# A change to a kernel

A Trainium2 kernel in raw Bass. Each change is traced through the code before it is run; then its result is given, and at the end why.

## The kernel

This version passes the check below. Parts that the changes do not touch are left out, as marked.

~~~python
import concourse.bass as bass
from concourse import mybir
import numpy as np
from collections import namedtuple
from contextlib import ExitStack, contextmanager
F32 = mybir.dt.float32
I32 = mybir.dt.int32
ALU = mybir.AluOpType
ACT = mybir.ActivationFunctionType
AX = mybir.AxisListType
MAX_OVER_PARTITIONS = bass.bass_isa.ReduceOp.max
P = 128
F = 128
# ... lines 14 to 17 left out
R = 8
T = 8
STACK = P // 32
GE = T * P
RING = 8
HALF = 4
# ... lines 24 to 29 stand in the diff
EPS = 1e-5
SOFTMAX_EPS = 1e-16
SLOPE = 0.2
SPREAD = 20.0
BIG = 3.0e38
Shapes = namedtuple("Shapes", "N E NT NP NW NG NB NBATCH BN units")
Unit = namedtuple("Unit", "u first tiles after at")
def shapes_of(n, e):
    nb = 7
    nbatch = n // (P * nb) + 1
    nbatch += 1 - nbatch % 2
    nt = nbatch * nb
    ng = -(-e // (GE * HALF)) * HALF
    return Shapes(n, e, nt, nt * P, nt * P + P, ng, nb, nbatch, nb * P, units_of(n, e, nt, ng))
def units_of(n, e, nt, ng):
# ... lines 45 to 49 left out
    units, first, at = [], 0, -APART
    for u, m in enumerate(sizes):
        end = (first + m) * P
        after = ng - 1 if end >= n else min(ng - 1, -(-(end + SLACK) * e // (n * GE)) - 1)
        at = max(after, at + APART)
# ... lines 55 to 59 left out
    for unit in sh.units:
        need[unit.after + 1:] = (unit.first + unit.tiles) * P
    return need
def wait(eng, sem, value):
    if isinstance(value, int) and value <= 0:
        return
    eng.wait_ge(sem, value)
# ... lines 67 to 70 left out
def sweep(eng, sh, stages):
    def at(n, parity):
        for fn, lag in stages:
# ... lines 74 to 82 left out
    if max(lag for _, lag in stages) == 1:
# ... lines 84 to 86 left out
        self.nc, self.ctx, self.sh, self.ins, self.out = nc, ctx, sh, ins, out
        self.phases = 0
        def sb(name, shape, dt=F32):
            return ctx.enter_context(nc.sbuf_tensor(name, shape, dt))
        self.x = sb("x_nodes", [P, sh.NT, F])
        self.acc = sb("acc_t", [P, 2, sh.NW])
# ... lines 93 to 96 left out
        self.reld = sb("reld_all", [P, sh.NG, T])
        self.adc = sb("adc", [P, sh.NT, 2 * H])
        self.att = sb("att", [P, sh.NT, 2 * H])
        self.degree = sb("degree", [P, sh.NT])
        self.ident = sb("ident", [P, P])
        self.iota_row = sb("iota_row", [P, P])
        self.iota_col = sb("iota_col", [P, 1])
        self.ones_row = sb("ones_row", [1, P])
# ... lines 105 to 120 left out
def phase(net, names, *rings):
# ... lines 122 to 131 left out
    with ExitStack() as ctx:
        def sb(name, shape, dt=F32):
            return ctx.enter_context(nc.sbuf_tensor(name + tag, shape, dt))
        def ps(name, shape):
            return ctx.enter_context(nc.psum_tensor(name + tag, shape, F32))
        scope = namedtuple("Scope", ["sb", "ps", "block"] + list(sems))
        with nc.Block() as block:
            yield scope(sb, ps, block, **sems)
    nc.clear_and_free_semaphores(handles)
    nc.all_engine_barrier()
def tiled(ap, n, width):
# ... lines 143 to 193 stand in the diff
             "checked", "check_copied", "check_turned", "index_in", "index_done", "index_out",
             "flag_max", "flag_row"]
    with phase(net, names) as s:
# ... lines 197 to 324 left out
        def _(pool):
            pool.wait_ge(s.flag_max, 1)
            nc.gpsimd.partition_all_reduce(worst_all[:, :], worst[:, 0:1], P, MAX_OVER_PARTITIONS).then_inc(s.flag_row, 1)
# ... lines 328 to 342 left out
    nc, sh = net.nc, net.sh
# ... lines 344 to 353 left out
    def copy(i, k):
        nc.scalar.wait_ge(s.x_turned, i + 1)
        wait(nc.scalar, s.product, i - 1)
        nc.scalar.copy(xt[:, k, :, :], px[k][:, 0:sh.NB, :]).then_inc(s.xt_ready, 1)
    return stage, turn, copy
def gat_tables(net, layer, keep_self):
    nc, sh = net.nc, net.sh
# ... lines 361 to 363 left out
        xb = s.sb("xb", [P, 2, sh.NB, F])
        xt = s.sb("xt", [P, 2, sh.NB, P])
        tab = s.sb("tab", [P, 2, sh.NB, TAB])
        most = s.sb("most", [P, 2 * H])
        most_all = s.sb("most_all", [P, 2 * H])
        spread_all = s.sb("spread_all", [1, H + 1])
        work = s.sb("work", [P, sh.NT, H])
        zeros = s.sb("zeros", [P, 2 * H])
        px = [s.ps(f"px{k}", [P, 8, P]) for k in range(2)]
# ... lines 373 to 376 left out
        stage, turn, copy = turn_nodes(net, s, xb, xt, px)
        @s.block.scalar
        def _(act):
            def keep(i, k):
                act.wait_ge(s.tab_done, i + 1)
                nc.scalar.copy(net.h_self[:, bass.ds(i * sh.NB, sh.NB), :], tab[:, k, :, 0:F]).then_inc(s.kept, 1)
            sweep(act, sh, [(copy, 0)] + ([(keep, 1)] if keep_self else []))
        @s.block.tensor
        def _(pe):
            def multiply(i, k):
                pe.wait_ge(s.xt_ready, i + 1)
                for q, half in enumerate(halves(sh)):
                    wait(pe, s.evacuated, 2 * i - 1 + q)
                    for t in range(half.start, half.stop):
                        last = nc.tensor.matmul(ph[:, t, 0:TAB], xt[:, k, t, :], w[:, :], start=True, stop=True)
                    last.then_inc(s.half_product, 1)
                pe.drain().then_inc(s.product, 1)
            sweep(pe, sh, [(turn, 0), (multiply, 1)])
# ... lines 395 to 425 left out
        def _(pool):
            sweep(pool, sh, [(stage, 0)])
            nc.gpsimd.memset(net.acc[:, 0, :], 0.0)
            nc.gpsimd.memset(net.acc[:, 1, :], 0.0)
            pool.wait_ge(s.bound, 1)
            nc.gpsimd.partition_all_reduce(most_all[:, :], most[:, :], P, MAX_OVER_PARTITIONS).then_inc(s.bound_all, 1)
# ... lines 432 to 445 left out
def segment_max(net, keep_self):
    nc, sh, a = net.nc, net.sh, net.ins
    names = ["started", "loaded", "gathered", "spread_over", "head_done", "c_done", "c_stored", "sp_passed",
             "pool_passed", "dve_passed"]
    with phase(net, names) as s:
# ... lines 451 to 456 left out
        most = s.sb("most", [P, sh.NT, H])
        work = s.sb("work", [P, sh.NT, H])
# ... lines 459 to 501 left out
        def _(dve):
            def body():
                nc.vector.memset(most[:, :, :], -BIG)
                dve.drain()
                with dve.Fori(0, sh.NG) as g:
                    dve.wait_ge(s.loaded, (g + 1) * 32)
                    for h in range(H):
                        dve.wait_ge(s.spread_over, g * H + h + 1)
                        dve.sem_inc(s.dve_passed, 1)
# ... lines 511 to 532 left out
def lags_of(first, count):
    return [first + i for i in range(count)]
def run_units(sh, step, pieces):
    for fn, lag in pieces:
        for unit in sh.units:
            if unit.at + lag == step:
                fn(unit)
def drive(sh, stages, pieces):
    most = max([lag for _, lag in stages] + [lag for _, lag in pieces] + [0])
    for step in range(max(sh.NG, sh.units[-1].at + 1) + most):
        for stage, lag in stages:
# ... lines 544 to 549 stand in the diff
            fn(unit)
def slow_visits(eng, sh, each_group, each_window):
    with eng.Fori(0, sh.NG) as g:
        if each_group is not None:
            each_group(g)
        if each_window is not None:
            with eng.Fori(0, sh.NT) as k:
                each_window(g * sh.NT + k, k)
# ... lines 558 to 570 left out
def tiles_of(unit):
    return slice(unit.first, unit.first + unit.tiles)
def unit_moments(nc, six, buf, m):
    for t in range(m):
        nc.vector.bn_stats(six[:, t, :], buf[:, t, :])
def variances(nc, six, work, m):
    dve = nc.vector
    mean2, apart, square, var = (work[:, k, 0:m] for k in range(4))
# ... lines 579 to 589 left out
def refine(nc, scale, shift, work, m):
    dve = nc.vector
    mean2, square, var = work[:, 0, 0:m], work[:, 2, 0:m], work[:, 3, 0:m]
    dve.tensor_tensor(square, scale[:, 0:m], scale[:, 0:m], ALU.mult)
    dve.drain()
    dve.scalar_tensor_tensor(square, square, -0.5, var, ALU.mult, ALU.mult)
    dve.drain()
    dve.scalar_tensor_tensor(scale[:, 0:m], square, 1.5, scale[:, 0:m], ALU.add, ALU.mult)
    dve.drain()
    dve.scalar_tensor_tensor(shift[:, 0:m], mean2, -0.5, scale[:, 0:m], ALU.mult, ALU.mult)
def gat_pass(net, layer):
    nc, sh, a = net.nc, net.sh, net.ins
    last = layer == 1
# ... lines 603 to 606 left out
    with phase(net, names, ["gathered"], RING, ["operands_in", "hot_stored"], HALF) as s:
        idx = s.sb("idx", [P, T], I32)
        dsts = s.sb("dsts", [P, T], I32)
        reld = s.sb("reld", [P, T])
        rows = s.sb("rows", [P, RING, T, TAB])
        hot = s.sb("hot", [P, HALF, T, P])
# ... lines 613 to 617 left out
        sums = s.sb("sums", [P, 2, SUMS])
        six = s.sb("six", [P, UNIT, 6])
        work = s.sb("work", [P, 4, UNIT])
        scale = s.sb("scale", [P, UNIT])
        shift = s.sb("shift", [P, UNIT])
# ... lines 623 to 625 left out
            vec = s.sb("vec", [P, 3, F])
# ... lines 627 to 633 left out
            xt = s.sb("xt", [P, UNIT, P])
            tab = s.sb("tab", [P, 2, UNIT, HID])
        p_adc = [s.ps(f"p_adc{k}", [P, T, 64]) for k in range(2)]
        p_sum = s.ps("p_sum", [P, 512])
# ... lines 638 to 641 left out
        p_iota, p_vec = p_keep[:, 0, :], p_keep[:, 1:4, :]
# ... lines 643 to 807 left out
            def outer_factors(unit):
                dve.wait_ge(s.rooted, 2 * unit.u + 2)
                refine(nc, scale, shift, work, unit.tiles)
                dve.drain().then_inc(s.factors, 1)
# ... lines 812 to 888 left out
            def root(unit):
                act.wait_ge(s.variance, (2 if last else 1) * unit.u + 1)
                nc.scalar.activation(scale[:, 0:unit.tiles], work[:, 2, 0:unit.tiles], ACT.Sqrt).then_inc(s.rooted, 1)
            def inner_normalise(unit):
                act.wait_ge(s.factors, 2 * unit.u + 1)
                for t in range(unit.tiles):
                    end = nc.scalar.activation(o[:, t, :], o[:, t, :], ACT.Identity, scale=scale[:, t:t + 1], bias=shift[:, t:t + 1])
                end.then_inc(s.inner_normed, 1)
            def outer_root(unit):
                act.wait_ge(s.variance, 2 * unit.u + 2)
                nc.scalar.activation(scale[:, 0:unit.tiles], work[:, 2, 0:unit.tiles], ACT.Sqrt).then_inc(s.rooted, 1)
            def normalise(unit):
                act.wait_ge(s.factors, 2 * unit.u + 2 if last else unit.u + 1)
                for t in range(unit.tiles):
                    tile = net.x[:, unit.first + t, :]
                    end = nc.scalar.activation(tile, tile, ACT.Identity, scale=scale[:, t:t + 1], bias=shift[:, t:t + 1])
                end.then_inc(s.normed, 1)
            def copy_x(unit):
                act.wait_ge(s.x_turned, unit.u + 1)
                nc.scalar.copy(xt[:, 0:unit.tiles, :], pa[:, 0:unit.tiles, :]).then_inc(s.xt_ready, 1)
# ... lines 909 to 957 left out
            def turn_x(unit):
                pe.wait_ge(s.normed, unit.u + 1)
                for t in range(unit.tiles):
                    end = nc.tensor.transpose(pa[:, t, :], net.x[:, unit.first + t, :], net.ident[:, :])
                end.then_inc(s.x_turned, 1)
            def multiply(unit):
                pe.wait_ge(s.xt_ready, unit.u + 1)
                for t in range(unit.tiles):
                    end = nc.tensor.matmul(ph[t // 2][:, t % 2, :], xt[:, t, :], w1x[:, :], start=True, stop=True)
                end.then_inc(s.node_product, 1)
# ... lines 968 to 979 left out
            def pieces(fast):
                rest = [] if last else [(turn_x, 6), (multiply, 7)]
                return [(lambda unit: turn_sums(unit, fast), 3)] + rest
# ... lines 983 to 991 left out
def rel_pass(net):
    nc, sh, a = net.nc, net.sh, net.ins
# ... lines 994 to 996 left out
    with phase(net, names, ["gathered"], RING) as s:
        idx = s.sb("idx", [P, T], I32)
        dsts = s.sb("dsts", [P, T], I32)
        reld = s.sb("reld", [P, T])
        rows = s.sb("rows", [P, RING, T, F])
        hot = s.sb("hot", [P, HALF, T, P])
        lw = s.sb("lw", [P, F])
        six = s.sb("six", [P, UNIT, 6])
        work = s.sb("work", [P, 4, UNIT])
        scale = s.sb("scale", [P, UNIT])
        shift = s.sb("shift", [P, UNIT])
        xt = s.sb("xt", [P, UNIT, P])
        new_xt = s.sb("new_xt", [P, UNIT, P])
        tab = s.sb("tab", [P, 2, UNIT, TAB])
        most = s.sb("most", [P, 2 * H])
# ... lines 1012 to 1015 left out
        p_sum = [s.ps(f"p_sum{k}", [P, 512]) for k in range(2)]
        p_iota = s.ps("p_iota", [P, P])
        px = s.ps("px", [P, UNIT, P])
        pu = s.ps("pu", [P, UNIT, P])
# ... lines 1020 to 1146 left out
        def _(act):
            def copy_x(unit):
                act.wait_ge(s.x_turned, unit.u + 1)
                wait(act, s.node_product, unit.u)
                nc.scalar.copy(xt[:, 0:unit.tiles, :], px[:, 0:unit.tiles, :]).then_inc(s.xt_ready, 1)
            def root(unit):
                act.wait_ge(s.variance, unit.u + 1)
                nc.scalar.activation(scale[:, 0:unit.tiles], work[:, 2, 0:unit.tiles], ACT.Sqrt).then_inc(s.rooted, 1)
            def normalise(unit):
                act.wait_ge(s.factors, unit.u + 1)
                for t in range(unit.tiles):
                    tile = net.x[:, unit.first + t, :]
                    end = nc.scalar.activation(tile, tile, ACT.Identity, scale=scale[:, t:t + 1], bias=shift[:, t:t + 1])
                end.then_inc(s.normed, 1)
# ... lines 1161 to 1167 left out
            pieces = [(copy_x, 2), (root, 4), (normalise, 5), (copy_new, 6), (keep, 8)]
# ... lines 1169 to 1175 left out
        def _(pe):
            def add_up(n):
# ... lines 1178 to 1180 left out
                for t in range(T):
                    end = nc.tensor.matmul(p_sum[n % 2][:, 0:P], rows[:, n % RING, t, :], hot[:, n % HALF, t, :], start=(t == 0), stop=(t == T - 1))
                end.then_inc(s.summed, 1)
            def turn_x(unit):
                wait(pe, s.new_ready, unit.u)
                for t in range(unit.tiles):
                    end = nc.tensor.transpose(px[:, t, :], net.x[:, unit.first + t, :], net.ident[:, :])
                end.then_inc(s.x_turned, 1)
            def multiply(unit, fast):
                pe.wait_ge(s.added, unit.after + 1 if fast else sh.NG * sh.NT)
                pe.wait_ge(s.xt_ready, unit.u + 1)
                wait(pe, s.variance, unit.u)
                for t in range(unit.tiles):
                    cols = slice((unit.first + t) * P, (unit.first + t + 1) * P)
                    nc.tensor.matmul(pu[:, t, :], net.acc[:, 0, cols], net.ident[:, :], start=True, stop=False)
                    end = nc.tensor.matmul(pu[:, t, :], xt[:, t, :], lw[:, :], start=False, stop=True)
                end.then_inc(s.node_product, 1)
            def turn_new(unit):
                pe.wait_ge(s.normed, unit.u + 1)
                for t in range(unit.tiles):
                    end = nc.tensor.transpose(px[:, t, :], net.x[:, unit.first + t, :], net.ident[:, :])
                end.then_inc(s.new_turned, 1)
            def tables(unit):
                pe.wait_ge(s.new_ready, unit.u + 1)
                wait(pe, s.tab_done, unit.u)
                for t in range(unit.tiles):
                    end = nc.tensor.matmul(ph[t // 2][:, t % 2, 0:TAB], new_xt[:, t, :], net.gat_w[1][:, :], start=True, stop=True)
                end.then_inc(s.tab_product, 1)
            def slow_window(v, k):
                pe.wait_ge(s.onehot, v + 1)
                for t in range(T):
                    end = nc.tensor.matmul(p_sum[0][:, 0:P], rows[:, 0, t, :], hot[:, 0, t, :], start=(t == 0), stop=(t == T - 1))
                end.then_inc(s.summed, 1)
            def pieces(fast):
                return [(turn_x, 2), (lambda unit: multiply(unit, fast), 3), (turn_new, 6), (tables, 7)]
            def fast():
                drive(sh, [(add_up, 0)], pieces(True))
            def slow():
                slow_visits(pe, sh, None, slow_window)
                drive_units(sh, pieces(False))
            pe.wait_ge(s.always, 1)
            pe.wait_ge(s.weights_in, 16)
            pick(pe, net, fast, slow)
# ... lines 1224 to 1230 stand in the diff
        reld = s.sb("reld", [P, T])
        rows = s.sb("rows", [P, RING, T, HID])
        hot = s.sb("hot", [P, HALF, T, P])
        eat = s.sb("eat", [P, HALF, T // STACK, P])
        w1e = s.sb("w1e", [P, STACK, HID])
        w1em = s.sb("w1em", [P, 1])
# ... lines 1237 to 1247 stand in the diff
            def load(n):
                half = n % HALF
                wait(sp, s.edge_product, 2 * (n - HALF + 1))
                sp.dma_start(eat[:, half, :, :], a["edge_t"][n:n + 1, :, :, :].rearrange("g k h e -> k (g h) e")).then_inc(s.operands_in[half], 16)
            def load_hot(n):
                half = n % HALF
                wait(sp, s.summed, n - HALF + 1)
                sp.dma_start(hot[:, half, :, :].rearrange("p t e -> p (t e)"), net.hot_table[n:n + 1, :, :].rearrange("g p e -> p (g e)")).then_inc(s.hot_in[half], 16)
            def load_slow(g):
                sp.dma_start(idx[:, :], a["src_cols"][bass.ds(g, 1), :, :].rearrange("g p t -> p (g t)")).then_inc(s.index_in, 16)
                sp.dma_start(dsts[:, :], a["dst_cols"][bass.ds(g, 1), :, :].rearrange("g p t -> p (g t)")).then_inc(s.index_in, 16)
                sp.dma_start(eat[:, 0, :, :], a["edge_t"][bass.ds(g, 1), :, :, :].rearrange("g k h e -> k (g h) e")).then_inc(s.index_in, 16)
                sp.wait_ge(s.added, (g + 1) * sh.NT)
                sp.sem_inc(s.sp_passed, 1)
            sp.wait_ge(s.w1e_zero, 1)
            for j in range(STACK):
# ... lines 1264 to 1273 stand in the diff
            def gather(n):
                wait(pool, s.summed, n - RING + 1)
                for t in range(T):
# ... lines 1277 to 1280 left out
            def gather_slow(g):
                pool.wait_ge(s.index_in, (g + 1) * 48)
                pool.sem_inc(s.pool_passed, 1)
# ... lines 1284 to 1294 left out
        def _(dve):
            def add_product(slot, done):
                for half in range(2):
                    dve.wait_ge(s.edge_product, done + half + 1)
                    tt = slice(half * T // 2, (half + 1) * T // 2)
                    nc.vector.tensor_tensor(rows[:, slot, tt, :], rows[:, slot, tt, :], p_pre[half][:, :, :], ALU.add).then_inc(s.pre, 1)
            def affine(slot):
                nc.vector.reciprocal(stats[:, slot, 1, :], stats[:, slot, 0, :])
                dve.drain()
                for t in range(T):
                    nc.vector.scalar_tensor_tensor(rows[:, slot, t, :], rows[:, slot, t, :], stats[:, slot, 1, t:t + 1], p_affine[:, 0, :], ALU.mult, ALU.mult)
                dve.drain()
                nc.vector.tensor_tensor(rows[:, slot, :, :], rows[:, slot, :, :], over_tiles(p_affine[:, 1, :], T, HID), ALU.add).then_inc(s.scaled, 1)
            def pre(n):
                dve.wait_ge(s.gathered[n % RING], (n // RING + 1) * 16 * T)
                add_product(n % RING, 2 * n)
            def scale(n):
                dve.wait_ge(s.deviation, n + 1)
                affine(n % RING)
            def add(n):
                first = window(dve, net, n)
                dve.wait_ge(s.summed, n + 1)
                part = net.acc[:, :, bass.ds(first, P)]
                nc.vector.tensor_tensor(part, part, p_sum[n % 2][:, :, :], ALU.add)
                dve.drain().then_inc(s.added, 1)
            def slow_group(g):
                dve.wait_ge(s.index_in, (g + 1) * 48)
                dve.wait_ge(s.gathered[0], (g + 1) * 16 * T)
                add_product(0, 2 * g)
                dve.wait_ge(s.deviation, g + 1)
                affine(0)
            def slow_window(v, k):
                nc.vector.tensor_scalar(reld[:, :], dsts[:, :], net.slow_base[:, bass.ds(k, 1)], None, ALU.subtract)
                dve.drain()
                nc.vector.tensor_tensor(hot[:, 0, :, :], tiled(reld[:, :], T, P), over_tiles(p_iota[:, :], T, P), ALU.is_equal)
                dve.drain().then_inc(s.onehot, 1)
                dve.wait_ge(s.summed, v + 1)
# ... lines 1332 to 1337 stand in the diff
            dve.drain().then_inc(s.w1e_zero, 1)
            dve.wait_ge(s.weights_in, 16 * (STACK + 2))
            nc.vector.tensor_copy(p_affine[:, 0, :], gamma[:, :])
            nc.vector.tensor_copy(p_affine[:, 1, :], beta[:, :])
            for j in range(STACK):
# ... lines 1343 to 1346 left out
                nc.vector.tensor_scalar(mean, mean, -1.0 / HID, None, ALU.mult)
                dve.drain()
                nc.vector.tensor_scalar(block, block, mean, None, ALU.add)
# ... lines 1350 to 1358 stand in the diff
            def squares(slot, done):
                for t in range(T):
                    if t % (T // 2) == 0:
                        act.wait_ge(s.pre, done + t // (T // 2) + 1)
                    nc.scalar.activation(junk[:, t, :], rows[:, slot, t, :], ACT.Square, accum_out=stats[:, slot, 0, t:t + 1])
                act.drain()
                nc.scalar.activation(stats[:, slot, 0, :], stats[:, slot, 0, :], ACT.Sqrt, scale=1.0 / HID, bias=eps[:, 0:1]).then_inc(s.deviation, 1)
            def square(n):
                wait(act, s.scaled, n - RING + 1)
                squares(n % RING, 2 * n)
            def gelu(n):
                act.wait_ge(s.scaled, n + 1)
                nc.scalar.activation(rows[:, n % RING, :, :], rows[:, n % RING, :, :], ACT.Gelu).then_inc(s.hidden, 1)
            def slow_group(g):
                squares(0, 2 * g)
# ... lines 1374 to 1383 stand in the diff
            def products(ring, half):
                for j in range(T // 2):
                    end = nc.tensor.matmul(p_pre[half][:, j, :], eat[:, ring, half, :], w1e[:, j, :], start=True, stop=True)
                end.then_inc(s.edge_product, 1)
            def edges(n):
                pe.wait_ge(s.operands_in[n % HALF], (n // HALF + 1) * 16)
                for half in range(2):
                    wait(pe, s.pre, 2 * n - 1 + half)
                    products(n % HALF, half)
            def add_up(n):
                k, half = n % 2, n % HALF
                pe.wait_ge(s.hidden, n + 1)
                pe.wait_ge(s.hot_in[half], (n // HALF + 1) * 16)
                wait(pe, s.added, n - 1)
                for b in range(2):
# ... lines 1399 to 1404 stand in the diff
                    products(0, half)
                pe.wait_ge(s.hidden, g + 1)
                pe.sem_inc(s.pe_passed, 1)
            def slow_window(v, k):
                pe.wait_ge(s.onehot, v + 1)
                for b in range(2):
                    for t in range(T):
# ... lines 1412 to 1539 stand in the diff
             "bias_product", "bias_copied",
             "dve_scaled", "act_scaled", "stored0", "stored1", "sp_passed"]
    with phase(net, names) as s:
# ... lines 1543 to 1548 left out
        work = s.sb("work", [P, R, F])
        bg_all = s.sb("bg_all", [P, R])
        logit = s.sb("logit", [P, 2, sh.NB, R])
        xb = s.sb("xb", [P, 2, sh.NB, F])
        xt = s.sb("xt", [P, 2, sh.NB, P])
        gate = s.sb("gate", [P, 2, sh.NB, R])
        tab = s.sb("tab", [P, 2, sh.NB, R, F])
        px = s.ps("px", [P, 8, P])
# ... lines 1557 to 1564 left out
        def _(pool):
            def stage(i, k):
                wait(pool, s.x_turned, i - 1)
                pool.sem_inc(s.pool_passed, 1)
                nc.gpsimd.tensor_copy(xb[:, k, :, :], net.x[:, bass.ds(i * sh.NB, sh.NB), :]).then_inc(s.x_staged, 1)
            sweep(pool, sh, [(stage, 0)])
            nc.gpsimd.memset(net.acc[:, 0, :], 0.0)
            nc.gpsimd.memset(net.acc[:, 1, :], 0.0)
        @s.block.scalar
        def _(act):
            def copy(i, k):
                act.wait_ge(s.x_turned, i + 1)
                wait(act, s.product, (i - 1) * sh.NB)
                nc.scalar.copy(xt[:, k, :, :], px[:, 0:sh.NB, :]).then_inc(s.xt_ready, 1)
# ... lines 1579 to 1590 left out
        def _(pe):
            def turn(i, k):
# ... lines 1593 to 1597 left out
            def multiply(i, k):
# ... lines 1599 to 1616 left out
        def _(dve):
            def fill(i, k):
# ... lines 1619 to 1622 left out
                for t in range(sh.NB):
# ... lines 1624 to 1628 left out
                    nc.vector.tensor_tensor(tab[:, k, t, 0:by_dve, :], tab[:, k, t, 0:by_dve, :], tiled(gate[:, k, t, 0:by_dve], by_dve, F), ALU.mult).then_inc(s.dve_scaled, 1)
            dve.wait_ge(s.w_in, 64)
# ... lines 1631 to 1645 left out
        def _(sp):
            def store(i, k):
                for t in range(sh.NB):
                    sp.wait_ge(s.dve_scaled, i * sh.NB + t + 1)
                    sp.wait_ge(s.act_scaled, i * sh.NB + t + 1)
                    sp.sem_inc(s.sp_passed, 1)
                    sp.dma_start(table[bass.ds(i * sh.NB + t, 1), :, :].rearrange("t p c -> p (t c)"),
                                 tab[:, k, t, :, :].rearrange("p r f -> p (r f)")).then_inc(stored[k], 16)
            for to, of in [(w[:, :, :], a["L2_gnn_W"].rearrange("r i o -> i r o")),
                           (b[:, :, :], a["L2_gnn_bias_term"].rearrange("r o -> (r o)").partition_broadcast(P).rearrange("p (r o) -> p r o", r=R)),
                           (gw[:, :, :], a["L2_gnn_gate_weight"].rearrange("r o q -> (r o q)").partition_broadcast(P).rearrange("p (r o) -> p r o", r=R)),
                           (gb[:, :], a["L2_gnn_gate_bias"].rearrange("r q -> (r q)").unsqueeze(0))]:
                sp.dma_start(to, of).then_inc(s.w_in, 16)
            sweep(sp, sh, [(store, 0)])
            for k in range(2):
                wait(sp, stored[k], uses_of(sh, k) * sh.NB * 16)
def build(nc, sh, ins, out, only=None):
    with ExitStack() as ctx:
        net = Net(nc, ctx, sh, ins, out)
        net.only = only
        prepare(net)
        gat_tables(net, 0, keep_self=False)
# ... lines 1668 to 1674 stand in the diff
        segment_max(net, keep_self=True)
        gat_pass(net, 1)
WEIGHTS = ["L0_gnn_coeffs_t", "L0_gnn_lin_weight", "L0_gnn_lin_bias", "L0_gnn_att_src", "L0_gnn_att_dst",
           "L1_gnn_W1", "L1_gnn_b1", "L1_gnn_g1", "L1_gnn_be1", "L1_gnn_W2", "L1_gnn_b2", "L1_gnn_Wu",
           "L1_gnn_bu", "L1_gnn_gu", "L1_gnn_beu", "L2_gnn_W", "L2_gnn_bias_term", "L2_gnn_gate_weight",
# ... lines 1680 to 1707 left out
def program(nc, inputs, only=None):
    sh = shapes_of(inputs["x"].shape[0], inputs["src"].shape[0])
# ... lines 1710 to 1723 left out
~~~

## The check

Each version is built for the chip and then run in the instruction-level simulator with its race detector on. The run must end, and the outputs must be finite and agree with the reference within bounds. A version can fail by a data race, a semaphore race, a deadlock, NaN or inf, wrong values, a read of memory that it has not written, or a refusal by the build. The simulator fills memory that was never written with NaN and refuses most reads of bytes that still belong to an earlier tile.

## Change 1, to the kernel above

~~~diff
--- before.py
+++ after.py
@@ -24,6 +24,7 @@
 UNIT = 4
 SLACK = 64
 APART = 5
+WEIGHTS_FIRST = -7
 ONE, AS = F, F + 1
 TAB = AS + 2 * H
 SUMS = AS + H
@@ -143,51 +144,6 @@
     return ap.unsqueeze(2).broadcast_to([P, n, width])
 def over_tiles(ap, n, width):
     return ap.unsqueeze(1).broadcast_to([P, n, width])
-def one_tile(buf, t):
-    return buf[:, bass.ds(t, 1), :].rearrange("p t f -> p (t f)")
-def moments(nc, sh, six, buf, i):
-    for t in range(sh.NB):
-        nc.vector.bn_stats(one_tile(six, i * sh.NB + t), one_tile(buf, i * sh.NB + t))
-def norm_factors(nc, s, n, scale, shift, six, work):
-    dve = nc.vector
-    mean2, apart, square, var = (work[:, k, :] for k in range(4))
-    dve.tensor_tensor(mean2, six[:, :, 1], six[:, :, 4], ALU.add)
-    dve.tensor_tensor(apart, six[:, :, 1], six[:, :, 4], ALU.subtract)
-    dve.tensor_tensor(var, six[:, :, 2], six[:, :, 5], ALU.add)
-    dve.drain()
-    dve.tensor_tensor(square, apart, apart, ALU.mult)
-    dve.drain()
-    dve.scalar_tensor_tensor(var, square, F / 4.0, var, ALU.mult, ALU.add)
-    dve.drain()
-    dve.tensor_scalar(var, var, 1.0 / F, EPS, ALU.mult, ALU.add)
-    dve.drain()
-    dve.reciprocal(square, var)
-    dve.drain().then_inc(s.variance, 1)
-    dve.wait_ge(s.rooted, n)
-    dve.tensor_tensor(square, scale, scale, ALU.mult)
-    dve.drain()
-    dve.scalar_tensor_tensor(square, square, -0.5, var, ALU.mult, ALU.mult)
-    dve.drain()
-    dve.scalar_tensor_tensor(scale, square, 1.5, scale, ALU.add, ALU.mult)
-    dve.drain()
-    dve.scalar_tensor_tensor(shift, mean2, -0.5, scale, ALU.mult, ALU.mult)
-    dve.drain().then_inc(s.factors, 1)
-def root(nc, s, n, scale, work):
-    nc.scalar.wait_ge(s.variance, n)
-    nc.scalar.activation(scale, work[:, 2, :], ACT.Sqrt).then_inc(s.rooted, 1)
-    nc.scalar.wait_ge(s.factors, n)
-def normalise_on_act(nc, sh, out, buf, scale, shift, i):
-    for t in range(sh.NB):
-        tile = i * sh.NB + t
-        last = nc.scalar.activation(one_tile(out, tile), one_tile(buf, tile), ACT.Identity,
-                                    scale=scale[:, bass.ds(tile, 1)], bias=shift[:, bass.ds(tile, 1)])
-    return last
-def normalise_on_dve(nc, sh, out, buf, scale, shift, i):
-    for t in range(sh.NB):
-        tile = i * sh.NB + t
-        last = nc.vector.tensor_scalar(one_tile(out, tile), one_tile(buf, tile), scale[:, bass.ds(tile, 1)],
-                                       shift[:, bass.ds(tile, 1)], ALU.mult, ALU.add)
-    return last
 def prepare(net):
     nc, sh, a = net.nc, net.sh, net.ins
     names = ["loaded", "x_in", "combined", "turned", "turned_copied", "folded", "folded_copied",
@@ -544,6 +500,14 @@
             if 0 <= step - lag < sh.NG:
                 stage(step - lag)
         run_units(sh, step, pieces)
+def weave(sh, parts):
+    most = max([lag for _, lag, _ in parts])
+    for step in range(max(sh.NG, sh.units[-1].at + 1) + most):
+        for fn, lag, by_unit in parts:
+            if by_unit:
+                run_units(sh, step, [(fn, lag)])
+            elif 0 <= step - lag < sh.NG:
+                fn(step - lag)
 def drive_units(sh, pieces):
     for unit in sh.units:
         for fn, _ in pieces:
@@ -1224,7 +1188,8 @@
 def mlp_pass(net):
     nc, sh, a = net.nc, net.sh, net.ins
     names = ["always", "weights_in", "onehot", "summed", "added", "edge_product", "pre", "deviation",
-             "scaled", "hidden", "w1e_zero", "index_in", "pool_passed", "sp_passed", "dve_passed", "act_passed", "pe_passed"]
+             "scaled", "hidden", "w1e_zero", "unit_in", "w2_turned", "w2_copied", "w2u", "w2u_ready",
+             "x_turned", "xt_ready", "node_product", "variance", "rooted", "factors", "inner_normed", "node_scaled", "activated", "normed", "index_in", "pool_passed", "sp_passed", "dve_passed", "act_passed", "pe_passed"]
     with phase(net, names, ["gathered"], RING, ["operands_in", "hot_in"], HALF) as s:
         idx = s.sb("idx", [P, T], I32)
         dsts = s.sb("dsts", [P, T], I32)
@@ -1237,11 +1202,26 @@
         gamma = s.sb("gamma", [P, HID])
         beta = s.sb("beta", [P, HID])
         junk = s.sb("junk", [P, T, HID])
+        w2 = s.sb("w2", [P, 2, F])
+        w2t = s.sb("w2t", [P, 2, F])
+        b2 = s.sb("b2", [P, 1])
+        wu = s.sb("wu", [P, 2, F])
+        w2u = s.sb("w2u", [P, 3, F])
+        bu = s.sb("bu", [1, F])
+        vec = s.sb("vec", [P, 2, F])
+        xt = s.sb("xt", [P, UNIT, P])
+        o = s.sb("o", [P, UNIT, F])
+        six = s.sb("six", [P, UNIT, 6])
+        work = s.sb("work", [P, 2, 4, UNIT])
+        scales = s.sb("scale", [P, 2, UNIT])
+        shifts = s.sb("shift", [P, 2, UNIT])
         stats = s.sb("stats", [P, RING, 2, T])
         eps = s.sb("eps", [P, 1])
         p_pre = [s.ps(f"p_pre{k}", [P, T // 2, HID]) for k in range(2)]
-        p_sum = [s.ps(f"p_sum{k}", [P, 2, P]) for k in range(2)]
+        p_sums = s.ps("p_sum", [P, 2, 2, P])
+        p_sum = [p_sums[:, k, :, :] for k in range(2)]
         p_affine = s.ps("p_affine", [P, 2, HID])
+        pu = s.ps("pu", [P, UNIT, P])
         p_iota = s.ps("p_iota", [P, P])
         @s.block.sync
         def _(sp):
@@ -1264,10 +1244,22 @@
                 sp.dma_start(w1e[j * ED:(j + 1) * ED, j, :], a["L1_gnn_W1"][F:F + ED, :]).then_inc(s.weights_in, 16)
             sp.dma_start(gamma[:, :], a["L1_gnn_g1"].partition_broadcast(P)).then_inc(s.weights_in, 16)
             sp.dma_start(beta[:, :], a["L1_gnn_be1"].partition_broadcast(P)).then_inc(s.weights_in, 16)
+            def load_unit_weights(unit):
+                if unit.u:
+                    return
+                for to, of in [(w2[:, :, :], a["L1_gnn_W2"].rearrange("(k p) o -> p k o", p=P)),
+                               (b2[:, :], a["L1_gnn_b2"].unsqueeze(1)),
+                               (wu[:, :, :], a["L1_gnn_Wu"].rearrange("(k p) o -> p k o", p=P)),
+                               (bu[:, :], a["L1_gnn_bu"].unsqueeze(0)),
+                               (vec[:, 0, :], a["L1_gnn_gu"].partition_broadcast(P)),
+                               (vec[:, 1, :], a["L1_gnn_beu"].partition_broadcast(P))]:
+                    sp.dma_start(to, of).then_inc(s.unit_in, 16)
+            pieces = [(load_unit_weights, WEIGHTS_FIRST)]
             def fast():
-                drive(sh, [(load, 0), (load_hot, 0)], [])
+                drive(sh, [(load, 0), (load_hot, 0)], pieces)
             def slow():
                 slow_visits(sp, sh, load_slow, None)
+                drive_units(sh, pieces)
             pick(sp, net, fast, slow)
         @s.block.gpsimd
         def _(pool):
@@ -1332,6 +1324,50 @@
                 part = net.acc[:, :, bass.ds(k * P, P)]
                 nc.vector.tensor_tensor(part, part, p_sum[0][:, :, :], ALU.add)
                 dve.drain().then_inc(s.added, 1)
+            def copy_w2t(unit):
+                if unit.u:
+                    return
+                dve.wait_ge(s.w2_turned, 1)
+                nc.vector.tensor_copy(w2t[:, :, :], pu[:, 0:2, :])
+                dve.drain().then_inc(s.w2_copied, 1)
+                dve.wait_ge(s.w2u, 1)
+                nc.vector.tensor_copy(w2u[:, :, :], pu[:, 0:3, :])
+                dve.drain().then_inc(s.w2u_ready, 1)
+            def join(unit):
+                m, k = unit.tiles, unit.u % 2
+                dve.wait_ge(s.node_product, unit.u + 1)
+                for t in range(m):
+                    nc.vector.scalar_tensor_tensor(o[:, t, :], w2u[:, 2, :], net.degree[:, unit.first + t:unit.first + t + 1], pu[:, t, :], ALU.mult, ALU.add)
+                dve.drain()
+                unit_moments(nc, six, o, m)
+                dve.drain()
+                variances(nc, six, work[:, k, :, :], m)
+                dve.drain().then_inc(s.variance, 1)
+            def inner_factors(unit):
+                dve.wait_ge(s.rooted, 2 * unit.u + 1)
+                refine(nc, scales[:, unit.u % 2, :], shifts[:, unit.u % 2, :], work[:, unit.u % 2, :, :], unit.tiles)
+                dve.drain().then_inc(s.factors, 1)
+            def node_affine(unit):
+                m = unit.tiles
+                dve.wait_ge(s.inner_normed, unit.u + 1)
+                nc.vector.tensor_tensor(o[:, 0:m, :], o[:, 0:m, :], over_tiles(vec[:, 0, :], m, F), ALU.mult)
+                dve.drain()
+                nc.vector.tensor_tensor(o[:, 0:m, :], o[:, 0:m, :], over_tiles(vec[:, 1, :], m, F), ALU.add)
+                dve.drain().then_inc(s.node_scaled, 1)
+            def residual(unit):
+                m, k, tiles = unit.tiles, unit.u % 2, tiles_of(unit)
+                dve.wait_ge(s.activated, unit.u + 1)
+                nc.vector.scalar_tensor_tensor(net.x[:, tiles, :], net.x[:, tiles, :], 2.0, o[:, 0:m, :], ALU.mult, ALU.add)
+                dve.drain()
+                unit_moments(nc, six, net.x[:, tiles, :], m)
+                dve.drain()
+                variances(nc, six, work[:, k, :, :], m)
+                dve.drain().then_inc(s.variance, 1)
+            def outer_factors(unit):
+                dve.wait_ge(s.rooted, 2 * unit.u + 2)
+                refine(nc, scales[:, unit.u % 2, :], shifts[:, unit.u % 2, :], work[:, unit.u % 2, :, :], unit.tiles)
+                dve.drain().then_inc(s.factors, 1)
+            pieces = [(copy_w2t, WEIGHTS_FIRST + 2), (join, 4), (inner_factors, 6), (node_affine, 7), (residual, 8), (outer_factors, 10)]
             nc.vector.memset(eps[:, :], EPS)
             nc.vector.tensor_copy(p_iota[:, :], net.iota_row[:, :])
             nc.vector.memset(w1e[:, :, :], 0.0)
@@ -1350,9 +1386,10 @@
                 dve.drain()
             dve.drain().then_inc(s.always, 1)
             def fast():
-                drive(sh, [(pre, 0), (add, 3), (scale, 1)], [])
+                drive(sh, [(pre, 0), (add, 3), (scale, 1)], pieces)
             def slow():
                 slow_visits(dve, sh, slow_group, slow_window)
+                drive_units(sh, pieces)
             pick(dve, net, fast, slow)
         @s.block.scalar
         def _(act):
@@ -1374,10 +1411,37 @@
                 act.wait_ge(s.scaled, g + 1)
                 act.sem_inc(s.act_passed, 1)
                 nc.scalar.activation(rows[:, 0, :, :], rows[:, 0, :, :], ACT.Gelu).then_inc(s.hidden, 1)
+            def copy_x(unit):
+                act.wait_ge(s.x_turned, unit.u + 1)
+                nc.scalar.copy(xt[:, 0:unit.tiles, :], pu[:, 0:unit.tiles, :]).then_inc(s.xt_ready, 1)
+            def inner_root(unit):
+                act.wait_ge(s.variance, 2 * unit.u + 1)
+                nc.scalar.activation(scales[:, unit.u % 2, 0:unit.tiles], work[:, unit.u % 2, 2, 0:unit.tiles], ACT.Sqrt).then_inc(s.rooted, 1)
+            def inner_normalise(unit):
+                k = unit.u % 2
+                act.wait_ge(s.factors, 2 * unit.u + 1)
+                for t in range(unit.tiles):
+                    end = nc.scalar.activation(o[:, t, :], o[:, t, :], ACT.Identity, scale=scales[:, k, t:t + 1], bias=shifts[:, k, t:t + 1])
+                end.then_inc(s.inner_normed, 1)
+            def node_gelu(unit):
+                act.wait_ge(s.node_scaled, unit.u + 1)
+                nc.scalar.activation(o[:, 0:unit.tiles, :], o[:, 0:unit.tiles, :], ACT.Gelu).then_inc(s.activated, 1)
+            def outer_root(unit):
+                act.wait_ge(s.variance, 2 * unit.u + 2)
+                nc.scalar.activation(scales[:, unit.u % 2, 0:unit.tiles], work[:, unit.u % 2, 2, 0:unit.tiles], ACT.Sqrt).then_inc(s.rooted, 1)
+            def outer_normalise(unit):
+                k = unit.u % 2
+                act.wait_ge(s.factors, 2 * unit.u + 2)
+                for t in range(unit.tiles):
+                    tile = net.x[:, unit.first + t, :]
+                    end = nc.scalar.activation(tile, tile, ACT.Identity, scale=scales[:, k, t:t + 1], bias=shifts[:, k, t:t + 1])
+                end.then_inc(s.normed, 1)
             def fast():
-                drive(sh, [(square, 0), (gelu, 1)], [])
+                weave(sh, [(inner_normalise, 7, True), (outer_normalise, 11, True), (square, 0, False), (inner_root, 5, True), (outer_root, 9, True),
+                           (gelu, 1, False), (node_gelu, 8, True), (copy_x, 2, True)])
             def slow():
                 slow_visits(act, sh, slow_group, None)
+                drive_units(sh, [(copy_x, 2), (inner_root, 5), (inner_normalise, 7), (node_gelu, 8), (outer_root, 9), (outer_normalise, 11)])
             pick(act, net, fast, slow)
         @s.block.tensor
         def _(pe):
@@ -1399,6 +1463,36 @@
                     for t in range(T):
                         end = nc.tensor.matmul(p_sum[k][:, b, :], rows[:, n % RING, t, b * F:(b + 1) * F], hot[:, half, t, :], start=(t == 0), stop=(t == T - 1))
                 end.then_inc(s.summed, 1)
+            def make_w2u(unit):
+                if unit.u:
+                    return
+                pe.wait_ge(s.unit_in, 96)
+                for k in range(2):
+                    end = nc.tensor.transpose(pu[:, k, :], w2[:, k, :], net.ident[:, :])
+                end.then_inc(s.w2_turned, 1)
+                pe.wait_ge(s.w2_copied, 1)
+                for k in range(2):
+                    nc.tensor.matmul(pu[:, k, :], w2t[:, k, :], wu[:, 1, :], start=True, stop=True)
+                nc.tensor.matmul(pu[:, 2, :], b2[:, 0:1].broadcast_to([P, P]), wu[:, 1, :], start=True, stop=True).then_inc(s.w2u, 1)
+            def turn_x(unit):
+                if unit.u == 0:
+                    pe.wait_ge(s.w2u_ready, 1)
+                wait(pe, s.variance, 2 * unit.u - 1)
+                for t in range(unit.tiles):
+                    end = nc.tensor.transpose(pu[:, t, :], net.x[:, unit.first + t, :], net.ident[:, :])
+                end.then_inc(s.x_turned, 1)
+            def multiply(unit, fast):
+                pe.wait_ge(s.added, unit.after + 1 if fast else sh.NG * sh.NT)
+                pe.wait_ge(s.xt_ready, unit.u + 1)
+                for t in range(unit.tiles):
+                    cols = slice((unit.first + t) * P, (unit.first + t + 1) * P)
+                    nc.tensor.matmul(pu[:, t, :], xt[:, t, :], wu[:, 0, :], start=True, stop=False)
+                    nc.tensor.matmul(pu[:, t, :], net.acc[:, 0, cols], w2u[:, 0, :], start=False, stop=False)
+                    nc.tensor.matmul(pu[:, t, :], net.acc[:, 1, cols], w2u[:, 1, :], start=False, stop=False)
+                    end = nc.tensor.matmul(pu[:, t, :], net.ones_row[:, :], bu[:, :], start=False, stop=True)
+                end.then_inc(s.node_product, 1)
+            def pieces(fast):
+                return [(make_w2u, WEIGHTS_FIRST + 2), (turn_x, 2), (lambda unit: multiply(unit, fast), 4)]
             def slow_group(g):
                 pe.wait_ge(s.index_in, (g + 1) * 48)
                 for half in range(2):
@@ -1412,128 +1506,12 @@
                         end = nc.tensor.matmul(p_sum[0][:, b, :], rows[:, 0, t, b * F:(b + 1) * F], hot[:, 0, t, :], start=(t == 0), stop=(t == T - 1))
                 end.then_inc(s.summed, 1)
             def fast():
-                drive(sh, [(edges, 0), (add_up, 2)], [])
+                drive(sh, [(edges, 0), (add_up, 2)], pieces(True))
             def slow():
                 slow_visits(pe, sh, slow_group, slow_window)
+                drive_units(sh, pieces(False))
             pe.wait_ge(s.always, 1)
             pick(pe, net, fast, slow)
-def mlp_finish(net):
-    nc, sh, a = net.nc, net.sh, net.ins
-    names = ["w_in", "w2_turned", "w2_copied", "w2u", "w2u_ready", "pool_passed", "x_staged", "x_turned", "sums_staged", "xt_ready", "product", "read",
-             "variance", "rooted", "normed", "scaled", "activated", "factors", "act_passed"]
-    with phase(net, names) as s:
-        w2 = s.sb("w2", [P, 2, F])
-        w2t = s.sb("w2t", [P, 2, F])
-        b2 = s.sb("b2", [P, 1])
-        wu = s.sb("wu", [P, 2, F])
-        w2u = s.sb("w2u", [P, 3, F])
-        vec = s.sb("vec", [P, 3, F])
-        xb = s.sb("xb", [P, 2, sh.NB, F])
-        xt = s.sb("xt", [P, 2, sh.NB, P])
-        sums = s.sb("sums", [P, 2, 2, sh.NB, P])
-        o = s.sb("o", [P, sh.NT, F])
-        six = s.sb("six", [P, sh.NT, 6])
-        work = s.sb("work", [P, 4, sh.NT])
-        scale = s.sb("scale", [P, sh.NT])
-        shift = s.sb("shift", [P, sh.NT])
-        px = [s.ps(f"px{k}", [P, 8, P]) for k in range(2)]
-        pu = [s.ps(f"pu{k}", [P, 8, P]) for k in range(2)]
-        nb = sh.NB
-        on_act = max(1, sh.NBATCH // 2)
-        stage, turn, copy = turn_nodes(net, s, xb, xt, px)
-        @s.block.sync
-        def _(sp):
-            for to, of in [(w2[:, :, :], a["L1_gnn_W2"].rearrange("(k p) o -> p k o", p=P)),
-                           (b2[:, :], a["L1_gnn_b2"].unsqueeze(1)),
-                           (wu[:, :, :], a["L1_gnn_Wu"].rearrange("(k p) o -> p k o", p=P)),
-                           (vec[:, 2, :], a["L1_gnn_bu"].partition_broadcast(P)),
-                           (vec[:, 0, :], a["L1_gnn_gu"].partition_broadcast(P)),
-                           (vec[:, 1, :], a["L1_gnn_beu"].partition_broadcast(P))]:
-                sp.dma_start(to, of).then_inc(s.w_in, 16)
-        @s.block.gpsimd
-        def _(pool):
-            sweep(pool, sh, [(stage, 0)])
-        @s.block.scalar
-        def _(act):
-            def stage_sums(i, k):
-                wait(act, s.product, i - 1)
-                for b in range(2):
-                    nc.scalar.copy(sums[:, k, b, :, :], net.acc[:, b, bass.ds(i * sh.BN, sh.BN)].rearrange("p (t n) -> p t n", n=P))
-                act.drain().then_inc(s.sums_staged, 1)
-            def normalise(i, k):
-                normalise_on_act(nc, sh, o, o, scale, shift, i)
-                act.drain().then_inc(s.normed, 1)
-            def gelu(i, k):
-                act.wait_ge(s.scaled, i + 1)
-                act.sem_inc(s.act_passed, 1)
-                nc.scalar.activation(o[:, bass.ds(i * nb, nb), :], o[:, bass.ds(i * nb, nb), :], ACT.Gelu).then_inc(s.activated, 1)
-            sweep(act, sh, [(stage_sums, 0), (copy, 0)])
-            root(nc, s, 1, scale[:, :], work)
-            sweep(act, sh, [(normalise, 0), (gelu, 1)])
-            root(nc, s, 2, scale[:, :], work)
-            with act.Fori(0, on_act) as i:
-                normalise_on_act(nc, sh, net.x, net.x, scale, shift, i)
-        @s.block.tensor
-        def _(pe):
-            def multiply(i, k):
-                pe.wait_ge(s.xt_ready, i + 1)
-                pe.wait_ge(s.sums_staged, i + 1)
-                wait(pe, s.read, i - 1)
-                for t in range(nb):
-                    nc.tensor.matmul(pu[k][:, t, :], xt[:, k, t, :], wu[:, 0, :], start=True, stop=False)
-                    nc.tensor.matmul(pu[k][:, t, :], sums[:, k, 0, t, :], w2u[:, 0, :], start=False, stop=False)
-                    last = nc.tensor.matmul(pu[k][:, t, :], sums[:, k, 1, t, :], w2u[:, 1, :], start=False, stop=True)
-                last.then_inc(s.product, 1)
-            pe.wait_ge(s.w_in, 96)
-            for k in range(2):
-                last = nc.tensor.transpose(pu[0][:, k, :], w2[:, k, :], net.ident[:, :])
-            last.then_inc(s.w2_turned, 1)
-            pe.wait_ge(s.w2_copied, 1)
-            for k in range(2):
-                nc.tensor.matmul(pu[1][:, k, :], w2t[:, k, :], wu[:, 1, :], start=True, stop=True)
-            nc.tensor.matmul(pu[1][:, 2, :], b2[:, 0:1].broadcast_to([P, P]), wu[:, 1, :], start=True, stop=True).then_inc(s.w2u, 1)
-            pe.wait_ge(s.w2u_ready, 1)
-            sweep(pe, sh, [(turn, 0), (multiply, 1)])
-        @s.block.vector
-        def _(dve):
-            def join(i, k):
-                tiles = bass.ds(i * nb, nb)
-                dve.wait_ge(s.product, i + 1)
-                nc.vector.tensor_tensor(o[:, tiles, :], pu[k][:, 0:nb, :], over_tiles(vec[:, 2, :], nb, F), ALU.add)
-                dve.drain().then_inc(s.read, 1)
-                for t in range(nb):
-                    tile = one_tile(o, i * nb + t)
-                    nc.vector.scalar_tensor_tensor(tile, w2u[:, 2, :], net.degree[:, bass.ds(i * nb + t, 1)], tile, ALU.mult, ALU.add)
-                dve.drain()
-                moments(nc, sh, six, o, i)
-            def affine(i, k):
-                tiles = bass.ds(i * nb, nb)
-                dve.wait_ge(s.normed, i + 1)
-                nc.vector.tensor_tensor(o[:, tiles, :], o[:, tiles, :], over_tiles(vec[:, 0, :], nb, F), ALU.mult)
-                dve.drain()
-                nc.vector.tensor_tensor(o[:, tiles, :], o[:, tiles, :], over_tiles(vec[:, 1, :], nb, F), ALU.add)
-                dve.drain().then_inc(s.scaled, 1)
-            def residual(i, k):
-                tiles = bass.ds(i * nb, nb)
-                dve.wait_ge(s.activated, i + 1)
-                nc.vector.scalar_tensor_tensor(net.x[:, tiles, :], net.x[:, tiles, :], 2.0, o[:, tiles, :], ALU.mult, ALU.add)
-                dve.drain()
-                moments(nc, sh, six, net.x, i)
-            dve.wait_ge(s.w2_turned, 1)
-            nc.vector.tensor_copy(w2t[:, :, :], pu[0][:, 0:2, :])
-            dve.drain().then_inc(s.w2_copied, 1)
-            dve.wait_ge(s.w2u, 1)
-            nc.vector.tensor_copy(w2u[:, :, :], pu[1][:, 0:3, :])
-            dve.drain().then_inc(s.w2u_ready, 1)
-            sweep(dve, sh, [(join, 0)])
-            dve.drain()
-            norm_factors(nc, s, 1, scale[:, :], shift[:, :], six, work)
-            sweep(dve, sh, [(affine, 0), (residual, 1)])
-            dve.drain()
-            norm_factors(nc, s, 2, scale[:, :], shift[:, :], six, work)
-            if on_act < sh.NBATCH:
-                with dve.Fori(on_act, sh.NBATCH) as i:
-                    normalise_on_dve(nc, sh, net.x, net.x, scale, shift, i)
 def rel_tables(net):
     nc, sh, a = net.nc, net.sh, net.ins
     names = ["w_in", "folded", "pool_passed", "x_staged", "x_turned", "xt_ready", "product", "read", "gate_product", "gate_logits", "gate_ready",
@@ -1668,7 +1646,6 @@
         segment_max(net, keep_self=False)
         gat_pass(net, 0)
         mlp_pass(net)
-        mlp_finish(net)
         rel_tables(net)
         net.h_self = ctx.enter_context(nc.sbuf_tensor("h_self", [P, sh.NT, F], F32))
         rel_pass(net)
~~~

### Trace

1. The hunks, in order.
- `WEIGHTS_FIRST = -7`: a lag.
- Whole-graph norm helpers removed.
- `weave`: `drive` with stages and unit pieces in one order.
- `mlp_pass` names: 14 new semaphores.
- New SBUF tiles `w2` to `shifts`; `p_sum` becomes two views of `p_sums`; new PSUM `pu`.
- Sync: six weight loads on `unit_in`.
- Vector: `copy_w2t`, `join`, factors, `node_affine`, `residual`.
- Scalar: six unit pieces, through `weave`.
- Tensor: `make_w2u`, `turn_x`, `multiply`.
- `mlp_finish` and its call removed; its waits go with it.

2. PSUM space. `p_affine` is `[P, 2, HID]`. `add_up` slices `b * F:(b + 1) * F` for two `b`, so HID = 256. `p_pre`: 4 × 256 × 4 = 4096 bytes each, 4 banks together. `p_sums`: 2 × 2 × 128 × 4 = 2048. `p_affine`: 2048. `pu`: 4 × 128 × 4 = 2048. `p_iota`: 512. The sum is 8192 + 6144 + 512 = 14848 of 16384 bytes, eight banks if each tensor starts a bank. It fits. New SBUF is about 11 KiB; the total needs `NT` and `NG`, which are not given.

3. Do the two `p_sum` views now share a bank? `p_sums` is 2048 bytes per partition, one bank's size: `p_sum[0]` is bytes 0 to 1023, `p_sum[1]` bytes 1024 to 2047, both on all 128 partitions. It follows two 4096-byte tensors. Before the change they were separate tensors.
- Writer: `add_up(n)` matmuls into `p_sum[n % 2]`, after `pe.wait_ge(s.hidden, n + 1)`, `hot_in`, and `wait(pe, s.added, n - 1)`.
- Reader: `add(n)`, after `dve.wait_ge(s.summed, n + 1)`, reads `p_sum[n % 2][:, :, :]`, then increments `added`.
- n = 0: no wait on `added`; writes `p_sum[0]`; `summed` = 1.
- n = 1: `wait(..., 0)` returns at once; writes `p_sum[1]`. `add(0)` is released by `summed` ≥ 1 and reads `p_sum[0]`.
- Middle n = 10: needs `added` ≥ 9, which is `add(8)`; `add(9)` reads the other half of the bank with no wait from this line.
- Last n = NG − 1: needs `add(NG − 3)` only.

4. Does another wait order `add(n − 1)` against `add_up(n)`? Vector's step s emits `pre(s)`, `add(s − 3)`, `scale(s − 1)`. `add_up(n)` needs `hidden` ≥ n + 1, from `gelu(n)`, which waits `scaled` ≥ n + 1, from `scale(n)` at Vector step n + 1. That step holds `add(n − 2)`, with its drain, before `scale(n)`. `add(n − 1)` comes at step n + 2, after `pre(n + 2)`. So the chain gives `add(n − 2)` only.
Other direction: `pre(n + 2)` waits `edge_product` from `edges(n + 2)`. Tensor's step n + 2 emits `edges(n + 2)` and then `add_up(n)`. So `add(n − 1)` follows `edges(n + 2)`, as `add_up(n)` does, and that does not order the two. With n = 1: Tensor runs `edges(3)`, `add_up(1)`; Vector runs `pre(3)`, `add(0)`. No printed line orders the sixteen matmuls into bytes 1024 to 2047 against the read of bytes 0 to 1023.
The Trainium skill, "PSUM — Partial Sum Buffer", states that two engines on one bank and quadrant at once collide even at disjoint columns, and that guards must go by bank and quadrant, not by address. This is an unordered TensorE write and VectorE read in one bank, for every n ≥ 1 of the fast path. `pick` is left out; the slow path uses `p_sum[0]` alone.

5. Written-bits in the shared bank. Each group's `start=(t == 0)` clears the bank's bits, not its data. Groups run one after another on Tensor, eight matmuls each, and matmuls complete in program order, so no open group loses its bits. Finished sums stay readable.

6. `pu`, one bank, three engines.
- Transposes of `w2` → `w2_turned` → Vector copy → `w2_copied` → matmuls → `w2u` → copy → `w2u_ready` → `turn_x(0)`. Chained throughout.
- `turn_x(u)` → `x_turned` → `copy_x` → `xt_ready` → `multiply` → `node_product` → `join`.
- `turn_x(1)` waits `variance` ≥ 1, which is `join(0)`. `turn_x(2)` waits ≥ 3: the order of increments is `join(0)`, `residual(0)`, `join(1)`, since lag 8 of unit 0 precedes lag 5 + 4 = 9. The third is `join(1)`, as needed.
- In `multiply`, each tile's four matmuls close before the next `start=True`. The bias matmul has K = 1: `ones_row` `[1, P]` and `bu` `[1, F]`, both from partition 0, into the same accumulation in order.

7. Is the negative lag reached? `make_w2u` runs at step `at − 5`, the loads at `at − 7`; steps start at 0. Unit 0 has `at = max(after, 0)`, and `after` depends on `n` and `e`, which are not printed. If `at` < 7 on the fast path the loads are never emitted and `unit_in` ≥ 96 or `w2u_ready` is never met. The printed lines do not decide it. `unit_in` 96 = six DMAs × 16, a full count.

8. Unit buffers, with units at least `APART` = 5 steps apart; steps relative to unit u.
- `o`: `join(u + 1)` at step 9 or later follows `residual(u)` at 8 on Vector, which waited `activated` and drained.
- `xt`: `copy_x(u + 1)` follows `turn_x(u + 1)`, after `join(u)`, after `multiply(u)`.
- `rooted`: `inner_root(u)` at 5, `outer_root(u)` at 9, `inner_root(u + 1)` at 10; counts 2u + 1, 2u + 2, 2u + 3 match.
- `factors`: 6, 10, then 11; matches.
- `work` and `scales` alternate on `u % 2`. `outer_root(u)` overwrites `scales` after `variance` ≥ 2u + 2, which follows `inner_normed`. `inner_root(u + 2)` at 15 overwrites after `outer_normalise(u)` at 11 on Scalar, with `copy_x(u + 2)` and its increments feeding `join(u + 2)` between them.
- `net.acc`: `multiply` waits `added` ≥ `after + 1`, reading static columns.

9. Deadlock? Vector step 8: `residual` waits `activated` from `node_gelu` in Scalar's step 8, which follows `square(s)` and `gelu(s − 1)`; those need `pre(s)` and `scale(s − 1)`, emitted earlier in Vector's step. `join` at 4 needs `multiply` at 4, needing `added` ≥ `after + 1`, emitted by Vector step `after + 3`. `turn_x(u + 1)` at 7 needs `join(u)` at 4. No cycle appears. The last piece, lag 11, falls at `at + 11`, inside `range(at + 1 + 11)`.

10. Weighing. PSUM space, operands, counts and the `pu` chain close on printed lines. Step 7 leaves a hang possible only for shapes not shown. Steps 3 and 4 give an unordered pair in one bank, first `add_up(1)` against `add(0)`, at step 3 of the pass, present on every fast-path schedule and ahead of any unit piece at lag 2 or more if `at` ≥ 7. The forecast is a PSUM bank conflict reported as a data race; a pass would need `pick` to take the slow path.

Verdict before the run: it fails with a data race (chance of passing: 14 in 100).

### Result

The version failed with a data race.

~~~text
PsumBankConflict: PSUM bank conflict (core 0): DVE READ(p_sum_5) and the earlier PE WRITE(p_sum_5) both use PSUM bank 4, partitions 0-31, and nothing orders them: the earlier instruction is PE instruction #2234 and engine DVE is only synchronized with PE instructions through #2221.
Prior Instruction I-26073 :  PE Matmult out=[dt.float32@p_sum_5_set+384:[[512, 128], [1, 128]]] in=[dt.float32@hot_5_set+1536:[[4096, 128], [1, 128]], dt.float32@rows_5_set+3200:[[16384, 128], [1, 128]]] start_tensor_calc=False stop_tensor_calc=False tile_size=(128, 128) tile_position=(0, 0) 
Current Instruction I-18670 : DVE TensorTensor out=[dt.float32@acc_t_set:R[DVE_tmp_18673][[12800, 128], [6400, 2], [1, 128]]] in=[dt.float32@acc_t_set:R[DVE_tmp_18673][[12800, 128], [6400, 2], [1, 128]], dt.float32@p_sum_5_set:[[512, 128], [1, 256]]] op=AluOpType.add 
~~~

## Trying a fix

Steps 3 and 4 found this: `add(n - 1)` is the DVE READ, `add_up(n)` the PE WRITE; the write's +384 lies in `p_sum[1]`, the read's start in `p_sum[0]`, both bank 4. `p_sums` must span two banks; the slow-path-only `p_iota` gives up its bank for `net.iota_row`.

~~~diff
--- before.py
+++ after.py
@@ -1219,9 +1219,8 @@
         eps = s.sb("eps", [P, 1])
         p_pre = [s.ps(f"p_pre{k}", [P, T // 2, HID]) for k in range(2)]
-        p_sums = s.ps("p_sum", [P, 2, 2, P])
-        p_sum = [p_sums[:, k, :, :] for k in range(2)]
+        p_sums = s.ps("p_sum", [P, 2, 4, P])
+        p_sum = [p_sums[:, k, 0:2, :] for k in range(2)]
         p_affine = s.ps("p_affine", [P, 2, HID])
         pu = s.ps("pu", [P, UNIT, P])
-        p_iota = s.ps("p_iota", [P, P])
         @s.block.sync
         def _(sp):
@@ -1319,5 +1318,5 @@
                 nc.vector.tensor_scalar(reld[:, :], dsts[:, :], net.slow_base[:, bass.ds(k, 1)], None, ALU.subtract)
                 dve.drain()
-                nc.vector.tensor_tensor(hot[:, 0, :, :], tiled(reld[:, :], T, P), over_tiles(p_iota[:, :], T, P), ALU.is_equal)
+                nc.vector.tensor_tensor(hot[:, 0, :, :], tiled(reld[:, :], T, P), over_tiles(net.iota_row[:, :], T, P), ALU.is_equal)
                 dve.drain().then_inc(s.onehot, 1)
                 dve.wait_ge(s.summed, v + 1)
@@ -1370,5 +1369,4 @@
             pieces = [(copy_w2t, WEIGHTS_FIRST + 2), (join, 4), (inner_factors, 6), (node_affine, 7), (residual, 8), (outer_factors, 10)]
             nc.vector.memset(eps[:, :], EPS)
-            nc.vector.tensor_copy(p_iota[:, :], net.iota_row[:, :])
             nc.vector.memset(w1e[:, :, :], 0.0)
             dve.drain().then_inc(s.w1e_zero, 1)
~~~

Each sum half now starts 2048 bytes apart, so `add(n - 1)` and `add_up(n)` use banks 4 and 5, and `wait(pe, s.added, n - 1)` orders reuse of each. The banks are 4 for `p_pre`, 2 for `p_sums`, 1 for `p_affine` and 1 for `pu`: eight, all full. The remaining risks are a left-out use of `p_iota`, the negative lag of step 7, and an ordering fault among the unit pieces that the early stop hid. A pass is likely. Chance of passing: 84 in 100.

The patched version passed the check.

The run confirms that the patched version ends with right values and no conflict; it was not run on a chip. The patch cures the fault by placement: no wait is added, and the overlap of `add_up(n)` with `add(n - 1)` stays. It gives up only the PSUM copy of the iota row. Two separate `p_sum` tensors, with `p_iota` still left out, would serve as well if each starts a bank. That `p_sums` must span two banks was too strong: waiting for `added` ≥ n before `add_up(n)` would also order the pair, but would give up that overlap. The `net.iota_row` read in `slow_window` belongs to the slow path, so this run does not prove it.

## Why change 1 failed

The Trainium skill, "PSUM — Partial Sum Buffer", gives the deciding rule: two engines on one bank and quadrant at once collide even at disjoint columns. On a chip an overlap raises a collision error and gives wrong reads. Before the change `p_sum0` and `p_sum1` were separate tensors, so `wait(pe, s.added, n - 1)`, which guards the same half only, was enough.

The trace in hindsight. The forecast was right, and steps 3 and 4 decided it. Two counts are off, and neither touches the verdict: step 1 gives 14 new semaphores where the diff adds 15, and step 2 gives about 11 KiB of new SBUF where the tiles add up to 10532 bytes, about 10 KiB.

Steps 4 and 10 left the path open because `pick` is left out; the message, with `p_sum[1]` in use, shows that the fast path ran. Step 7 left open whether the negative lag is reached, since `n` and `e` are not printed; the patched version keeps `WEIGHTS_FIRST` and ends, so that hang does not occur for these shapes. Step 2 assumed that each tensor starts a bank; bank 4 in the message fits this, but packing without gaps would fit it too, since the two `p_pre` tensors fill banks 0 to 3.

To carry over. When the two halves of a PSUM double buffer are merged into one tensor to free a bank, work out which 2 KiB banks each half covers: if any bank holds bytes of both halves on the same quadrant, a wait that protects only the same half does not order the matmuls into one half against the read of the other.
